# A change to a kernel

A Trainium2 kernel in Tile for eight cores. Each change is traced through the code before it is run; then its result is given, and at the end why.

## The inputs

From the reference program:

~~~python
kernel_name = 'mk_xattn_ffn_d1_seqx_r2_9a55a3'
~~~

The reference program's inputs, by name, type and shape, before any split over the cores:

~~~text
x: bfloat16 [2, 2048, 512]
ctx_1024: bfloat16 [2, 77, 512]
L0_xattn_Wq: bfloat16 [512, 512]
L0_xattn_bq: bfloat16 [512]
L0_xattn_Wk: bfloat16 [512, 512]
L0_xattn_bk: bfloat16 [512]
L0_xattn_Wv: bfloat16 [512, 512]
L0_xattn_bv: bfloat16 [512]
L0_xattn_Wo: bfloat16 [512, 512]
L0_xattn_bo: bfloat16 [512]
L0_ffn_Wg: bfloat16 [512, 2048]
L0_ffn_bg: bfloat16 [2048]
L0_ffn_Wu: bfloat16 [512, 2048]
L0_ffn_bu: bfloat16 [2048]
L0_ffn_Wd: bfloat16 [2048, 512]
L0_ffn_bd: bfloat16 [512]
L0_ffn_Wq: bfloat16 [512, 512]
L0_ffn_keys: bfloat16 [4, 64, 2, 64]
L0_ffn_down_embed: bfloat16 [2048, 512]
L0_ffn_up_embed: bfloat16 [2048, 512]
~~~

## The kernel

This version passes the check below.

~~~python
from contextlib import ExitStack
import concourse.bass as bass
from concourse import mybir
BF = mybir.dt.bfloat16
F32 = mybir.dt.float32
I32 = mybir.dt.int32
U32 = mybir.dt.uint32
ALU = mybir.AluOpType
ACTF = mybir.ActivationFunctionType
AX = mybir.AxisListType
H = 16
E = 32
S = 77
D = 512
NT = 4
SCALE = E ** -0.5
def input_shard_spec():
    return {
        "x": ("core_a", ("core_b", "hbm"), None),
        "ctx_1024": ("core_a", None, None),
    }
def kernel(tc, ins, outs):
    nc = tc.nc
    out = outs[0]
    pe, dve, act, pool, sp = nc.tensor, nc.vector, nc.scalar, nc.gpsimd, nc.sync
    with ExitStack() as st:
        cst = st.enter_context(tc.tile_pool(name="cst", bufs=1))
        wk = st.enter_context(tc.tile_pool(name="wk", bufs=2))
        mid = st.enter_context(tc.tile_pool(name="mid", bufs=1))
        est = ExitStack()
        ear = est.enter_context(tc.tile_pool(name="ear", bufs=1))
        ps2 = st.enter_context(tc.tile_pool(name="ps2", bufs=2, space=bass.MemoryType.PSUM))
        ps1 = st.enter_context(tc.tile_pool(name="ps1", bufs=4, space=bass.MemoryType.PSUM))
        def w2():
            return ps2.tile([128, 2, 512], F32, name="w2", tag="w2")
        def w1(dt=F32):
            return ps1.tile([128, 512 if dt == F32 else 1024], dt, name="w1", tag="w1")
        x_sb = ear.tile([128, NT, D], BF, name="x_sb")
        for T in range(NT):
            sp.dma_start(out=x_sb[:, T, :], in_=ins["x"][0, T * 128:T * 128 + 128, :])
        ctx_sb = ear.tile([S, D], BF, name="ctx_sb")
        act.dma_start(out=ctx_sb[:], in_=ins["ctx_1024"][0, :, :])
        act.preload_act_table_set("natural_log_exp_and_others")
        def load_w(eng, key, kc, n, name, pool_=cst, parts=1):
            t = pool_.tile([128, kc, n], BF, name=name)
            src = ins[key][:, :].rearrange("(c p) n -> p c n", p=128)
            m = n // parts
            for i in range(parts):
                eng.dma_start(out=t[:, :, i * m:i * m + m], in_=src[:, :, i * m:i * m + m])
            return t
        def load_t(key, n, name, pool_=ear):
            t = pool_.tile([128, 4, n], BF, name=name)
            sp.dma_start(out=t[:], in_=ins[key][:, :], transpose=True)
            return t
        wqT = load_t("L0_xattn_Wq", D, "wqT")
        wkT = load_t("L0_xattn_Wk", D, "wkT")
        wvT = load_t("L0_xattn_Wv", D, "wvT")
        wfT = load_t("L0_ffn_Wq", D, "wfT")
        woT = load_t("L0_xattn_Wo", D, "woT")
        wg = load_w(sp, "L0_ffn_Wg", 4, 2048, "wg", parts=2)
        wu = load_w(sp, "L0_ffn_Wu", 4, 2048, "wu", parts=2)
        dnT = load_t("L0_ffn_down_embed", 2048, "dnT", cst)
        wd = load_w(sp, "L0_ffn_Wd", 16, D, "wd")
        up = load_w(sp, "L0_ffn_up_embed", 16, D, "up")
        ones = ear.tile([128, 512], BF, name="ones")
        dve.memset(ones[:], 1.0)
        ident = cst.tile([128, 128], BF, name="ident")
        dve.memset(ident[:], 1.0)
        pool.affine_select(out=ident[:], in_=ident[:], pattern=[[-1, 128]], compare_op=ALU.is_equal,
                           fill=0.0, base=0, channel_multiplier=1)
        kbd = ear.tile([128, 4, 4, S], BF, name="kbd")
        dve.memset(kbd[:], 0.0)
        eps = cst.tile([128, 1], F32, name="eps")
        dve.memset(eps[:], 1e-5)
        bias_n = ear.tile([36, 128], BF, name="bias_n")
        for key, o, n in (("L0_xattn_bq", 0, 4), ("L0_ffn_bg", 4, 16), ("L0_ffn_bu", 20, 16)):
            pool.dma_start(out=bias_n[o:o + n, :], in_=ins[key][:].rearrange("(c p) -> c p", p=128))
        keys_n = ear.tile([64, 2, 4, 64], BF, name="keys_n")
        for p in range(2):
            pool.dma_start(out=keys_n[:, p], in_=ins["L0_ffn_keys"][:, :, p, :].rearrange("h k n -> k h n"))
        gbd = ear.tile([128, 4, 128], BF, name="gbd")
        pool.memset(gbd[:], 0.0)
        rows = ear.tile([128, 3, D], BF, name="rows")
        pool.memset(rows[:], 0.0)
        e0 = ear.tile([128, 128], BF, name="e0")
        dve.memset(e0[:], 0.0)
        dve.memset(e0[0:1, :], 1.0)
        for i, key in enumerate(("L0_xattn_bk", "L0_xattn_bv", "L0_xattn_bo")):
            pool.dma_start(out=rows[0:1, i, :], in_=ins[key][:].unsqueeze(0))
        nm = ear.tile([128, NT, 4, 32], BF, name="nm")
        pool.memset(nm[:], 0.0)
        sel = ear.tile([128, 4, 4, S], BF, name="sel")
        pool.memset(sel[:], 1.0)
        pool.affine_select(out=sel[:], in_=sel[:], pattern=[[-32, 4], [-1, 4], [0, S]],
                           compare_op=ALU.is_equal, fill=0.0, base=0, channel_multiplier=1)
        bd_b = ear.tile([128, D], BF, name="bd_b")
        pool.dma_start(out=bd_b[:], in_=ins["L0_ffn_bd"][:].partition_broadcast(128))
        iota_f = wk.tile([128, 128], F32, name="iota_f", bufs=1)
        pool.iota(iota_f[:], pattern=[[1, 128]], base=0, channel_multiplier=0, allow_small_or_imprecise_dtypes=True)
        iota_b = cst.tile([128, 128], BF, name="iota_b")
        pool.tensor_copy(iota_b[:], iota_f[:])
        x1 = cst.tile([128, NT, D], F32, name="x1")
        xn = ear.tile([128, NT, D], BF, name="xn")
        xnT = ear.tile([128, 4, 512], BF, name="xnT")
        hT = cst.tile([128, 4, 512], BF, name="hT")
        hb = ear.tile([128, NT, D], BF, name="hb")
        ctxT = ear.tile([128, 4, S], BF, name="ctxT")
        qT = ear.tile([128, 4, 512], BF, name="qT")
        vv = ear.tile([S, D], BF, name="vv")
        G = cst.tile([128, 4, 512], BF, name="G")
        bias = cst.tile([128, 36], F32, name="bias")
        vc, ac_ = dve.tensor_copy, act.copy
        state = {}
        def stats(src, key):
            stt = wk.tile([128, 6], F32, name="bn6")
            dve.bn_stats(stt[:], src)
            mv = wk.tile([128, 2], F32, name="bn2", bufs=4)
            dve.bn_aggr(mv[:], stt[:])
            state[key] = mv
        def rstd(key):
            mv = state[key]
            rs = wk.tile([128, 1], F32, name="rstd", bufs=4)
            act.activation(rs[:], mv[:, 1:2], ACTF.Ln, bias=eps[:], scale=1.0)
            act.activation(rs[:], rs[:], ACTF.Exp, scale=-0.5)
            state[key] = mv, rs
        def norm(src, dst, key):
            mv, rs = state[key]
            dve.tensor_scalar(dst, src, mv[:, 0:1], rs[:], op0=ALU.subtract, op1=ALU.mult)
        def tr(src, key):
            pt = w1(BF)
            for dc in range(4):
                pe.transpose(pt[:, dc * 128:dc * 128 + 128], src[:, dc * 128:dc * 128 + 128], ident[:])
            state[key] = pt
        def tr_copy(dst, key, copy=None):
            (copy or ac_)(dst, state[key][:, 0:512].rearrange("p (c t) -> p c t", c=4))
        def queries(hf, oc, eng):
            pq = w1()
            c0 = hf * 256
            for dc in range(4):
                pe.matmul(pq[:, 0:256], wqT[:, dc, oc * 128:oc * 128 + 128], xnT[:, dc, c0:c0 + 256], start=dc == 0, stop=dc == 3)
            o = qT[:, oc, c0:c0 + 256]
            if eng is act:
                act.activation(o, pq[:, 0:256], ACTF.Identity, bias=bias[:, oc:oc + 1], scale=1.0)
            else:
                dve.tensor_scalar(o, pq[:, 0:256], bias[:, oc:oc + 1], None, op0=ALU.add)
        def queries2(o2):
            pq = w2()
            for j in range(2):
                oc = 2 * o2 + j
                for dc in range(4):
                    pe.matmul(pq[:, j, 0:256], wqT[:, dc, oc * 128:oc * 128 + 128], xnT[:, dc, 256:512], start=dc == 0, stop=dc == 3)
            for j in range(2):
                oc = 2 * o2 + j
                act.activation(qT[:, oc, 256:512], pq[:, j, 0:256], ACTF.Identity, bias=bias[:, oc:oc + 1], scale=1.0)
        def keys():
            pkv = [w1()[:, 0:2 * S].rearrange("p (c s) -> p c s", c=2) for _ in range(2)]
            for oc in range(4):
                o = pkv[oc // 2][:, oc % 2, :]
                for dc in range(4):
                    pe.matmul(o, wkT[:, dc, oc * 128:oc * 128 + 128], ctxT[:, dc, :], start=dc == 0, stop=False)
                pe.matmul(o, rows[:, 0, oc * 128:oc * 128 + 128], e0[:, 0:S], start=False, stop=True)
            for j in range(2):
                for g in range(4):
                    (ac_, vc)[j](kbd[32 * g:32 * g + 32, 2 * j:2 * j + 2, g, :], pkv[j][32 * g:32 * g + 32])
        def warm(n):
            pw = w1()
            for _ in range(n):
                pe.matmul(pw[:], ones[:, 0:128], ones[:], start=True, stop=True)
        def values():
            pv = w1()
            for dc in range(4):
                pe.matmul(pv[0:S, :], ctxT[:, dc, :], wvT[:, dc, :], start=dc == 0, stop=False)
            pe.matmul(pv[0:S, :], e0[:, 0:S], rows[:, 1, :], start=False, stop=True)
            ac_(vv[:], pv[0:S, :])
        def row_max(T, ocs=range(4)):
            for oc in ocs:
                pm = w1()
                pe.matmul(pm[:, 0:4 * S], qT[:, oc, T * 128:T * 128 + 128], kbd[:, oc, :, :], start=True, stop=True)
                dve.tensor_reduce(nm[:, T, :, oc], pm[:, 0:4 * S].rearrange("p (g s) -> p g s", g=4),
                                  axis=AX.X, op=ALU.max, negate=True)
        def max_t(hf):
            pn = w1(BF)
            for i in range(2):
                pe.transpose(pn[:, i * 128:i * 128 + 128], nm[:, 2 * hf + i].rearrange("p g o -> p (g o)"), ident[:])
            nmT = ear.tile([128, 256], BF, name="nmT", bufs=2)
            dve.tensor_copy(nmT[:], pn[:, 0:256])
            PT = ear.tile([S, H, 256], BF, name="PT", bufs=2)
            atT = ear.tile([128, 4, 256], BF, name="atT", bufs=2)
            state["h", hf] = nmT, PT, atT
        def probs(hf, oc):
            nmT, PT, _ = state["h", hf]
            c0 = hf * 256
            pp = w2()
            ppv = pp[0:S].rearrange("p j (a t) -> p (j a) t", a=2)
            for g in range(4):
                pe.matmul(ppv[:, g, :], kbd[:, oc, g, :], qT[:, oc, c0:c0 + 256], start=True, stop=False)
                pe.matmul(ppv[:, g, :], sel[:, g, oc, :], nmT[:], start=False, stop=True)
            act.activation(PT[:, 4 * oc:4 * oc + 4, :], ppv, ACTF.Exp, scale=SCALE)
        def attend(hf, o2):
            _, PT, atT = state["h", hf]
            if hf:
                po = w2()
                pa, pz = po[:, 0, :], po[:, 1, :]
            else:
                pa, pz = w1()[:], w1()[:]
            for oc in (2 * o2, 2 * o2 + 1):
                c = (oc % 2) * 256
                for k in range(2):
                    for g in range(4):
                        h = 4 * oc + g
                        pe.matmul((pa, pz)[k][32 * g:32 * g + 32, c:c + 256], ones[0:S, 0:32] if k else vv[:, h * 32:h * 32 + 32],
                                  PT[:, h, :], start=True, stop=True, tile_position=(0, 32 * g))
            state["at", hf, o2] = pa, pz
        def inv(hf, o2):
            pa, pz = state["at", hf, o2]
            rs = wk.tile([128, 512], F32, name="rs")
            act.activation(rs[:], pz, ACTF.Ln)
            act.activation(rs[:], rs[:], ACTF.Exp, scale=-1.0)
            state["at", hf, o2] = pa, rs
        def scale(hf, o2):
            pa, rs = state["at", hf, o2]
            atT = state["h", hf][2]
            dve.tensor_tensor(atT[:, 2 * o2:2 * o2 + 2, :].rearrange("p c t -> p (c t)"), pa, rs[:], op=ALU.mult)
        def project(T, n=0):
            atT = state["h", T // 2][2]
            px = w1()
            for _ in range(n):
                pe.matmul(px[:], ones[:, 0:128], ones[:], start=True, stop=True)
            pe.matmul(px[:], ident[:], x_sb[:, T, :], start=True, stop=False)
            pe.matmul(px[:], e0[:], rows[:, 2, :], start=False, stop=False)
            for oc in range(4):
                pe.matmul(px[:], atT[:, oc, (T % 2) * 128:(T % 2) * 128 + 128], woT[:, oc, :], start=False, stop=oc == 3)
            state["px", T] = px[:]
        def fold_keys():
            pkk = w1(BF)
            for p in range(2):
                for hp in range(2):
                    c = p * 2 + hp
                    pe.transpose(pkk[:, c * 64:c * 64 + 64], keys_n[:, p, 2 * hp:2 * hp + 2, :].rearrange("k h n -> k (h n)"),
                                 ident[0:64, 0:64])
            for j in range(2):
                ac_(gbd[64 * j:64 * j + 64, :, 64 * j:64 * j + 64],
                    pkk[64 * j:64 * j + 64, 0:256].rearrange("p (c k) -> p c k", c=4))
        def fold(dc, copy):
            pg = w1()
            for c in range(4):
                pe.matmul(pg[:, c * 128:c * 128 + 128], wfT[:, c, dc * 128:dc * 128 + 128], gbd[:, c, :],
                          start=True, stop=True)
            copy(G[:, dc, :], pg[:])
        xT_ = lambda T: xnT[:, :, T * 128:T * 128 + 128]
        hT_ = lambda T: hT[:, :, T * 128:T * 128 + 128]
        def simil(T):
            psim = w1()
            for dc in range(4):
                pe.matmul(psim[:], hT[:, dc, T * 128:T * 128 + 128], G[:, dc, :], start=dc == 0, stop=dc == 3)
            sim = mid.tile([128, 512], F32, name="sim", bufs=NT)
            ac_(sim[:], psim[:])
            return sim
        pmlp = {}
        def mlp_mm(f, *halves):
            if f not in pmlp:
                if f % 2:
                    pmlp[f] = w1()[:], w1()[:]
                else:
                    pp = w2()
                    pmlp[f] = pp[:, 0, :], pp[:, 1, :]
            c0, n = (halves[0] * 256, 256 * len(halves))
            for j, w in enumerate((wg, wu)):
                for dc in range(4):
                    pe.matmul(pmlp[f][j][:, c0:c0 + n], w[:, dc, f * 128:f * 128 + 128], hT[:, dc, c0:c0 + n],
                              start=dc == 0, stop=dc == 3)
        px_ = lambda T: state["px", T]
        with tc.manual_schedule(engines={mybir.EngineType.PE, mybir.EngineType.Activation, mybir.EngineType.DVE}):
            warm(5)
            pt = w1(BF)
            for dc in range(4):
                pe.transpose(pt[:, dc * 128:dc * 128 + S], ctx_sb[:, dc * 128:dc * 128 + 128], ident[0:S, 0:S])
            ac_(ctxT[:], pt[:, 0:512].rearrange("p (c t) -> p c t", c=4)[:, :, 0:S])
            warm(4)
            for T in range(2):
                stats(x_sb[:, T, :], T + 10)
                rstd(T + 10)
            norm(x_sb[:, 0, :], xn[:, 0, :], 10)
            tr(xn[:, 0, :], 10)
            warm(2)
            stats(x_sb[:, 2, :], 12)
            tr_copy(xT_(0), 10)
            norm(x_sb[:, 1, :], xn[:, 1, :], 11)
            tr(xn[:, 1, :], 11)
            rstd(12)
            tr_copy(xT_(1), 11)
            bias_p = w1(BF)
            pe.transpose(bias_p[:, 0:36], bias_n[:], ident[0:36, 0:36])
            warm(2)
            ac_(bias[:], bias_p[:, 0:36])
            stats(x_sb[:, 3, :], 13)
            rstd(13)
            queries(0, 0, act)
            norm(x_sb[:, 2, :], xn[:, 2, :], 12)
            norm(x_sb[:, 3, :], xn[:, 3, :], 13)
            queries(0, 1, dve)
            tr(xn[:, 2, :], 12)
            queries(0, 2, act)
            tr(xn[:, 3, :], 13)
            queries(0, 3, dve)
            keys()
            tr_copy(xT_(2), 12)
            tr_copy(xT_(3), 13)
            row_max(0)
            queries2(0)
            row_max(1, (0, 1))
            values()
            row_max(1, (2, 3))
            queries2(1)
            fold_keys()
            max_t(0)
            fold(0, ac_)
            fold(1, ac_)
            probs(0, 0)
            row_max(2)
            probs(0, 1)
            row_max(3)
            probs(0, 2)
            probs(0, 3)
            attend(0, 0)
            inv(0, 0)
            max_t(1)
            attend(0, 1)
            inv(0, 1)
            scale(0, 0)
            scale(0, 1)
            probs(1, 0)
            probs(1, 1)
            project(0)
            project(1)
            stats(px_(0), 0)
            rstd(0)
            stats(px_(1), 1)
            rstd(1)
            probs(1, 2)
            probs(1, 3)
            norm(px_(0), hb[:, 0, :], 0)
            tr(hb[:, 0, :], 20)
            norm(px_(1), hb[:, 1, :], 1)
            tr(hb[:, 1, :], 21)
            vc(x1[:, 0, :], px_(0))
            vc(x1[:, 1, :], px_(1))
            tr_copy(hT_(0), 20, vc)
            tr_copy(hT_(1), 21, vc)
            fold(2, vc)
            fold(3, vc)
            attend(1, 0)
            inv(1, 0)
            attend(1, 1)
            inv(1, 1)
            sims = [simil(0), simil(1)]
            scale(1, 0)
            scale(1, 1)
            project(2)
            project(3)
            stats(px_(2), 2)
            rstd(2)
            norm(px_(2), hb[:, 2, :], 2)
            mlp_mm(0, 0)
            tr(hb[:, 2, :], 22)
            stats(px_(3), 3)
            rstd(3)
            norm(px_(3), hb[:, 3, :], 3)
            tr_copy(hT_(2), 22, vc)
            mlp_mm(1, 0)
            tr(hb[:, 3, :], 23)
            tr_copy(hT_(3), 23, vc)
            ac_(x1[:, 2, :], px_(2))
            ac_(x1[:, 3, :], px_(3))
        for T in range(NT):
            pool.tensor_tensor(x1[:, T, :], x1[:, T, :], bd_b[:], op=ALU.add)
        est.close()
        lat = st.enter_context(tc.tile_pool(name="lat", bufs=1, reuse_waits="tile"))
        Rt = []
        for i in range(2):
            r = lat.tile([128, 32, 4, 16], BF, name=f"R{i}")
            pool.memset(r[:], 0.0)
            Rt.append(r)
        CT = lat.tile([128, 16, 512], BF, name="CT")
        def topk(T, sim, v8, i8, s8, k8):
            t = T % 2
            for j in range(8):
                dve.max(v8[:, t, j, :], sim[:, j * 64:j * 64 + 64])
                dve.max_index(i8[:, t, j, :], v8[:, t, j, :], sim[:, j * 64:j * 64 + 64])
            alls = wk.tile([128, 4, 8, 8], F32, name="alls")
            dve.tensor_tensor(alls[:], v8[:, t, 0:4, :].unsqueeze(3).to_broadcast([128, 4, 8, 8]),
                              v8[:, t, 4:8, :].unsqueeze(2).to_broadcast([128, 4, 8, 8]), op=ALU.add)
            for h in range(4):
                a64 = alls[:, h].rearrange("p a b -> p (a b)")
                dve.max(s8[:, t, h, :], a64)
                dve.max_index(k8[:, t, h, :], s8[:, t, h, :], a64)
        def picks(v8, i8, s8, k8):
            NH = 8
            N = NH * 8
            tmp = lambda shape, dt, name: mid.tile(shape, dt, name=name, bufs=1)
            s8f = s8[:].rearrange("p t h k -> p (t h) k")
            e8 = tmp([128, NH, 8], F32, "e8")
            dve.tensor_tensor(e8[:], s8f, s8f[:, :, 0:1].to_broadcast([128, NH, 8]), op=ALU.subtract)
            act.activation(e8[:], e8[:], ACTF.Exp)
            z8 = tmp([128, NH, 1], F32, "z8")
            dve.tensor_reduce(z8[:, :, 0], e8[:], axis=AX.X, op=ALU.add)
            dve.reciprocal(z8[:], z8[:])
            w8 = tmp([128, N], F32, "w8")
            dve.tensor_tensor(w8[:].rearrange("p (n k) -> p n k", k=8), e8[:], z8[:].to_broadcast([128, NH, 8]),
                              op=ALU.mult)
            i8f = tmp([128, 2, 8, 8], BF, "i8f")
            dve.tensor_copy(i8f[:], i8[:])
            gat = []
            for half in range(2):
                ai = tmp([128, N], U32, f"ai{half}")
                k8f = k8[:].rearrange("p t h k -> p (t h k)")
                if half == 0:
                    dve.tensor_scalar(ai[:], k8f, 3, None, op0=ALU.logical_shift_right)
                else:
                    dve.tensor_scalar(ai[:], k8f, 7, None, op0=ALU.bitwise_and)
                af = tmp([128, N], BF, f"af{half}")
                dve.tensor_copy(af[:], ai[:])
                oh = tmp([128, N, 8], BF, f"oh{half}")
                dve.tensor_tensor(oh[:], af[:].unsqueeze(2).to_broadcast([128, N, 8]),
                                  iota_b[:, 0:8].unsqueeze(1).to_broadcast([128, N, 8]), op=ALU.is_equal)
                for t in range(2):
                    o = oh[:, t * 32:t * 32 + 32, :].rearrange("p (h k) a -> p h k a", h=4)
                    dve.tensor_tensor(o, o, i8f[:, t, 4 * half:4 * half + 4, :].unsqueeze(2).to_broadcast([128, 4, 8, 8]),
                                      op=ALU.mult)
                g = tmp([128, N], F32, f"g{half}")
                dve.tensor_reduce(g[:], oh[:], axis=AX.X, op=ALU.add)
                gat.append(g)
            idx = tmp([128, N], F32, "idx")
            dve.scalar_tensor_tensor(idx[:], gat[0][:], 64.0, gat[1][:], op0=ALU.mult, op1=ALU.add)
            idi = tmp([128, N], I32, "idi")
            dve.tensor_scalar(idi[:], idx[:], 2047.0, None, op0=ALU.min)
            idT = tmp([128, N], I32, "idT")
            dve.transpose(idT[:], idi[:])
            wT = tmp([128, N], F32, "wT")
            dve.transpose(wT[:], w8[:])
            vi = tmp([128, N], I32, "vi")
            dve.tensor_scalar(vi[:], idT[:], 127, None, op0=ALU.bitwise_and)
            ci = tmp([128, N], I32, "ci")
            dve.tensor_scalar(ci[:], idT[:], 7, None, op0=ALU.logical_shift_right)
            v2 = lat.tile([128, N, 2], BF, name="v2", bufs=2)
            dve.tensor_copy(v2[:], vi[:].unsqueeze(2).to_broadcast([128, N, 2]))
            c2 = lat.tile([128, N, 2], BF, name="c2", bufs=2)
            dve.tensor_copy(c2[:], ci[:].unsqueeze(2).to_broadcast([128, N, 2]))
            wb = lat.tile([128, N], BF, name="wb", bufs=2)
            dve.tensor_copy(wb[:], wT[:])
            return v2, c2, wb
        def onehots(T, v2, c2, wb):
            t = T % 2
            L = lat.tile([128, 32, 64, 2], BF, name="L", bufs=2)
            dve.tensor_tensor(L[:], iota_b[:].rearrange("p (v o) -> p v o", o=2).unsqueeze(1).to_broadcast([128, 32, 64, 2]),
                              v2[:, t * 32:t * 32 + 32, :].unsqueeze(2).to_broadcast([128, 32, 64, 2]), op=ALU.is_equal)
            oc = wk.tile([128, 32, 8, 2], BF, name="oc")
            dve.tensor_tensor(oc[:], iota_b[:, 0:16].rearrange("p (v o) -> p v o", o=2).unsqueeze(1).to_broadcast([128, 32, 8, 2]),
                              c2[:, t * 32:t * 32 + 32, :].unsqueeze(2).to_broadcast([128, 32, 8, 2]), op=ALU.is_equal)
            R = Rt[T % 2]
            for q in range(4):
                p0 = 32 * q
                pool.tensor_tensor(R[p0:p0 + 32, :, q, :], oc[p0:p0 + 32].rearrange("p g a o -> p g (a o)"),
                                   wb[p0:p0 + 32, t * 32:t * 32 + 32].unsqueeze(2).to_broadcast([32, 32, 16]), op=ALU.mult)
            return L, R
        def combine(T, L, R):
            for half in range(2):
                pc = w2()
                pcv = pc[:].rearrange("p a (g u) -> p (a g) u", u=64)
                for gg in range(16):
                    g = half * 16 + gg
                    pe.matmul(pcv[:, gg, :], L[:, g].rearrange("p v o -> p (v o)"), R[:, g].rearrange("p q c -> p (q c)"),
                              start=True, stop=True)
                pr = pcv.rearrange("p g (q c) -> p q c g", q=4)
                for q in range(4):
                    t0 = T * 128 + q * 32 + half * 16
                    act.copy(CT[:, :, t0:t0 + 16], pr[:, q])
        def route(hf):
            v8 = mid.tile([128, 2, 8, 8], F32, name="v8", bufs=2)
            i8 = mid.tile([128, 2, 8, 8], U32, name="i8", bufs=2)
            s8 = mid.tile([128, 2, 4, 8], F32, name="s8", bufs=2)
            k8 = mid.tile([128, 2, 4, 8], U32, name="k8", bufs=2)
            for T in (2 * hf, 2 * hf + 1):
                topk(T, sims[T], v8, i8, s8, k8)
            return picks(v8, i8, s8, k8)
        hm = lat.tile([128, 16, 512], BF, name="hm")
        def mlp(f):
            mlp_mm(f, *((1,) if f < 2 else (0, 1)))
            pg, pu = pmlp[f]
            sg = wk.tile([128, 512], BF, name="sg", bufs=3)
            act.activation(sg[:], pg, ACTF.Silu, bias=bias[:, 4 + f:5 + f], scale=1.0)
            ub = wk.tile([128, 512], BF, name="ub", bufs=3)
            act.activation(ub[:], pu, ACTF.Identity, bias=bias[:, 20 + f:21 + f], scale=1.0)
            dve.tensor_tensor(hm[:, f, :], ub[:], sg[:], op=ALU.mult)
        hs = lat.tile([128, 16, 512], BF, name="hs")
        def expert(c):
            pp = w2()
            for j in range(2):
                for dc in range(4):
                    pe.matmul(pp[:, j, :], dnT[:, dc, (c + j) * 128:(c + j) * 128 + 128], hT[:, dc, :],
                              start=dc == 0, stop=dc == 3)
            act.activation(hs[:, c:c + 2, :], pp[:], ACTF.Silu)
        def weigh(T):
            t0 = T * 128
            dve.tensor_tensor(hs[:, :, t0:t0 + 128], hs[:, :, t0:t0 + 128], CT[:, :, t0:t0 + 128], op=ALU.mult)
        y = lat.tile([128, NT, D], BF, name="y")
        py = {}
        def down(T, part, d0, n):
            if part == 0:
                py[T, d0] = w1()
            a, w = ((hm, wd), (hs, up))[part]
            for f in range(16):
                pe.matmul(py[T, d0][:, 0:n], a[:, f, T * 128:T * 128 + 128], w[:, f, d0:d0 + n],
                          start=part == 0 and f == 0, stop=part == 1 and f == 15)
            if part:
                dve.tensor_tensor(y[:, T, d0:d0 + n], py[T, d0][:, 0:n], x1[:, T, d0:d0 + n], op=ALU.add)
        lr = {}
        with tc.manual_schedule(engines={mybir.EngineType.PE, mybir.EngineType.Activation}):
            for f in range(16):
                mlp(f)
                if f in (1, 2):
                    sims.append(simil(f + 1))
                if f == 4:
                    pk_ = route(0)
                    lr[0] = onehots(0, *pk_)
                    lr[1] = onehots(1, *pk_)
                if f == 10:
                    combine(0, *lr[0])
                if f == 12:
                    combine(1, *lr[1])
            for c in range(0, 16, 2):
                expert(c)
                if c == 4:
                    pk_ = route(1)
                    lr[2] = onehots(2, *pk_)
                    lr[3] = onehots(3, *pk_)
            weigh(0)
            weigh(1)
            down(0, 0, 0, D)
            combine(2, *lr[2])
            down(0, 1, 0, D)
            down(1, 0, 0, D)
            combine(3, *lr[3])
            down(1, 1, 0, D)
            weigh(2)
            weigh(3)
        ev = [cst.tile([128, 2, 8 * D], BF, name="evA", tag="dnT"), cst.tile([128, 2, 8 * D], BF, name="evB", tag="wg")]
        ov = out[:, :, :].flatten_outer_dims().rearrange("(r t p) d -> p r t d", r=8, p=128)
        pieces = [(T, 0, D) for T in range(NT - 1)] + [(NT - 1, 0, 256), (NT - 1, 256, 256)]
        with tc.collective(replica_groups=[list(range(8))], shared_outs=[ev[0][:], ev[1][:]], sems=len(pieces)) as cc:
            dst = []
            for i, (T, d0, n) in enumerate(pieces):
                if T > 1:
                    down(T, 0, d0, n)
                    down(T, 1, d0, n)
                yy = y[:, T, d0:d0 + n]
                e = ev[T // 2][:, T % 2, 8 * d0:8 * d0 + 8 * n].rearrange("p (r d) -> p r d", r=8)
                cc.remote_dma_broadcast_einops(e, yy, remote_sem=cc.sems[i], repeat="R p f -> S p R f")
                dst.append(e)
            for i, (T, d0, n) in enumerate(pieces):
                cc.wait_inc(cc.sems[i], 16, acquire=[dst[i]])
                for r0 in (0, 4):
                    (sp if r0 else act).dma_start(out=ov[:, r0:r0 + 4, T, d0:d0 + n], in_=dst[i][:, r0:r0 + 4])
~~~

## The check

Each version is built for the chip and then run in the instruction-level simulator with its race detector on. The run must end, and the outputs must be finite and agree with the reference within bounds. A version can fail by a data race, a semaphore race, a deadlock, NaN or inf, wrong values, a read of memory that it has not written, or a refusal by the build. The simulator fills memory that was never written with NaN and refuses most reads of bytes that still belong to an earlier tile. Tile gives a tile its slot at its first write; tiles of one tag take their slots in the order in which the code first writes them, while other ready work may be reordered; a deadlock over slots is found when the kernel is built.

## Change 1, to the kernel above

~~~diff
--- before.py
+++ after.py
@@ -1,6 +1,7 @@
 from contextlib import ExitStack
 import concourse.bass as bass
 from concourse import mybir
+from concourse.libnrt import PhysicalAddress, get_dma_mask_from_physical, logical_to_physical_core_id
 BF = mybir.dt.bfloat16
 F32 = mybir.dt.float32
 I32 = mybir.dt.int32
@@ -547,17 +548,26 @@
         ev = [cst.tile([128, 2, 8 * D], BF, name="evA", tag="dnT"), cst.tile([128, 2, 8 * D], BF, name="evB", tag="wg")]
         ov = out[:, :, :].flatten_outer_dims().rearrange("(r t p) d -> p r t d", r=8, p=128)
         pieces = [(T, 0, D) for T in range(NT - 1)] + [(NT - 1, 0, 256), (NT - 1, 256, 256)]
+        dst = [ev[T // 2][:, T % 2, 8 * d0:8 * d0 + 8 * n].rearrange("p (r d) -> p r d", r=8) for T, d0, n in pieces]
+        for T, d0, n in pieces:
+            if T > 1:
+                down(T, 0, d0, n)
+                down(T, 1, d0, n)
         with tc.collective(replica_groups=[list(range(8))], shared_outs=[ev[0][:], ev[1][:]], sems=len(pieces)) as cc:
-            dst = []
+            for arm in tc.SwitchCoreId([mybir.EngineType.Pool], n=256):
+                r = arm.logical % 8
+                phys = [logical_to_physical_core_id(arm.logical - r + k, arm.node_id_4, trn_type="TRN2") for k in range(8)]
+                mask = [get_dma_mask_from_physical(phys[k], phys[0]) for k in range(8)]
+                root = PhysicalAddress.from_phys(phys[0], node_id=arm.node_id_4)
+                if r == 0:
+                    cc.wait_entry_barrier(synchronizes=[ev[0][:], ev[1][:]])
+                for i, (T, d0, n) in enumerate(pieces):
+                    if r:
+                        cc.remote_dma(dst[i][:, r], y[:, T, d0:d0 + n], remote_sem=cc.sems[i], pid=root.pnc,
+                                      routing_id=root.rid, dma_engine_mask=mask[r])
+                    else:
+                        cc.wait_inc(cc.sems[i], sum(bin(mask[k]).count("1") for k in range(1, 8)), acquire=[dst[i]])
             for i, (T, d0, n) in enumerate(pieces):
-                if T > 1:
-                    down(T, 0, d0, n)
-                    down(T, 1, d0, n)
-                yy = y[:, T, d0:d0 + n]
-                e = ev[T // 2][:, T % 2, 8 * d0:8 * d0 + 8 * n].rearrange("p (r d) -> p r d", r=8)
-                cc.remote_dma_broadcast_einops(e, yy, remote_sem=cc.sems[i], repeat="R p f -> S p R f")
-                dst.append(e)
-            for i, (T, d0, n) in enumerate(pieces):
-                cc.wait_inc(cc.sems[i], 16, acquire=[dst[i]])
-                for r0 in (0, 4):
-                    (sp if r0 else act).dma_start(out=ov[:, r0:r0 + 4, T, d0:d0 + n], in_=dst[i][:, r0:r0 + 4])
+                act.dma_start(out=ov[:, 0, T, d0:d0 + n], in_=y[:, T, d0:d0 + n])
+                for j, (r0, r1) in enumerate(((1, 4), (4, 8))):
+                    (sp, act)[j].dma_start(out=ov[:, r0:r1, T, d0:d0 + n], in_=dst[i][:, r0:r1])
~~~

### Trace

1. The diff, hunk by hunk.
- Import: adds `PhysicalAddress`, `get_dma_mask_from_physical` and `logical_to_physical_core_id`.
- `dst`: built before the collective, as five views of `ev[0]` (tag `dnT`) and `ev[1]` (tag `wg`).
- `down`: the calls for T = 2 and 3 move ahead of `tc.collective`. They touch PSUM tag `w1`, then `y`.
- Exchange: the broadcast from every core becomes a Pool switch on core id. Ranks 1 to 7 send to rank 0, and rank 0 waits on `cc.sems[i]`.
- Output: `ov[:, 0]` is now read from local `y`. `ov[:, 1:4]` and `ov[:, 4:8]` are read from `dst[i]`, on all cores. The wait ahead of these reads leaves the common code and stays only in the `r == 0` arm.

2. Shapes of `dst`. For piece 0 (T=0, d0=0, n=512) the view is `ev[0][:, 0, 0:4096]`, split as r=8, d=512. For piece 2 it is `ev[1][:, 0, 0:4096]`. Piece 3 takes `ev[1][:, 1, 0:2048]` and piece 4 takes `ev[1][:, 1, 2048:4096]`, both with d=256. A sender's `dst[i][:, r]` is [128, 512] or [128, 256] bf16, which equals `y[:, T, d0:d0 + n]`. No two pieces or ranks share bytes. Each `ev` tile needs 2*4096*2 = 16384 bytes per partition, and the `dnT` and `wg` tiles need 4*2048*2 = 16384. No space grows.

3. The moved `down` calls. Does a moved call use a tile too early? Down 2 takes one `w1` tile, 16 matmuls from `hm`/`wd`, then 16 from `hs`/`up`, and the Vector add writes `y[:, 2, 0:512]`. Pieces 3 and 4 do the same for 256 columns each. Part 0 has `start` only at f=0 and part 1 has `stop` at f=15, so each is one accumulation group in its own bank. Four `w1` buffers serve a tile whose last reader is the add. `weigh(2)` and `weigh(3)` were issued before and write the `hs` columns read here. These calls read neither `dnT` nor `wg`, so they do not hold the receive slots. This closes.

4. Old readers of the receive slots. `wg` is last read by `mlp_mm` and `dnT` by `expert`. A remote write arriving before those finish on rank 0 would be a race. The `r == 0` arm has `cc.wait_entry_barrier(synchronizes=[ev[0][:], ev[1][:]])`, and `shared_outs` names both tiles. Whether `cc.remote_dma` on ranks 1 to 7 waits for that barrier by itself is not printed, so no finding rests on it.

5. Semaphore counts. Passing code: each core waits for 16 per piece from a broadcast by eight cores, which is consistent with two increments per sender. Here rank 0 waits for the sum of bits in `mask[1]` to `mask[7]`, and sender r uses exactly `dma_engine_mask=mask[r]`. With two bits per mask the sum is 14 from seven senders. Piece i has its own `cc.sems[i]`, so no piece fills another's count. The Trainium skill's DMA page says the SDMA engines finish independently and only the full count means the data has landed; the wait asks for every sender's engines. Helper results are not printed, but sender and waiter use the same formula.

6. Rank 0, trip by trip. For i=0, ranks 1 to 7 write `dst[0][:, 1]` to `dst[0][:, 7]`. Rank 0 waits with `acquire=[dst[0]]`, then sp reads 1:4 and act reads 4:8. Column 0 is never sent and never read, because `ov[:, 0]` comes from `y`. Pieces 2 and 4 follow the same pattern. Every byte read on rank 0 was written, and the eight row groups come out in rank order.

7. Rank 3, same loop. Its arm takes `if r:`, so it issues five remote writes into the root's memory and no `wait_inc`. Who writes rank 3's own `dst[0][:, 1:8]`? Every remote write carries `pid=root.pnc`, which is always `phys[0]`. No local instruction writes `ev`. So no byte of `ev` on rank 3 is ever written under that name.

8. Does rank 3 read it? The output loop stands outside the switch: `(sp, act)[j].dma_start(out=ov[:, r0:r1, T, d0:d0 + n], in_=dst[i][:, r0:r1])`. It has no test on rank, so rank 3 reads `ev[0][:, 0, 512:4096]` for i=0. Those slots last held `dnT` and `wg` weights. That is a read of bytes of an earlier tile, or of a new tile never written. Timing cannot supply the missing writes, and the same holds on ranks 1 to 7.

9. Could it be harmless? The layout suggests that only rank 0's output is meant to count, since other ranks also put their own `y` into `ov[:, 0]`. Which cores' outputs are compared is not printed. Even so, the read itself happens during the run on seven cores, and the check refuses such reads whatever the output is used for. Only if `shared_outs` or the acquire traced in the other arm marks the bytes as written would it slip through, and no printed line shows that.

10. Weighing. Space, PSUM groups, and the root's count and data all close. The certain fault is the unconditional read of `dst` on ranks 1 to 7, met at the first output DMA after the switch. Wrong values on those cores would only follow if the read were allowed. The forecast is a refused read of unwritten or stale bytes, with some chance that the root-only design is accepted.

Verdict before the run: it reads memory that it has not written, or goes out of bounds (chance of passing: 35 in 100).

### Result

The version read memory that it had not written, or went out of bounds.

~~~text
concourse.bass_interp.WorkerFailure: Worker process crashed during simulation: 4 (exit code 1), 5 (exit code 1), 7 (exit code 1)
Worker 4 raised RuntimeError: Attempt to read data for sbuf tensor evA_1559 (id: 180) accessed memory that's potentially conflicting with
- dnT_136 (line 53, id: 15)
(The other workers' errors are in this exception's `raised`, and on stderr.)
~~~

## Trying a fix

Steps 7 and 8 found this fault. On worker 4, the output loop reads `evA` through `dst[0]`, whose slot (tag `dnT`) still holds `dnT_136` because every send targets `phys[0]`. The read belongs in the `r == 0` arm; `dst[2]` to `dst[4]` need the same.

~~~diff
--- before.py
+++ after.py
@@ -568,6 +568,5 @@
                     else:
                         cc.wait_inc(cc.sems[i], sum(bin(mask[k]).count("1") for k in range(1, 8)), acquire=[dst[i]])
+                        pool.dma_start(out=ov[:, 1:8, T, d0:d0 + n], in_=dst[i][:, 1:8])
             for i, (T, d0, n) in enumerate(pieces):
                 act.dma_start(out=ov[:, 0, T, d0:d0 + n], in_=y[:, T, d0:d0 + n])
-                for j, (r0, r1) in enumerate(((1, 4), (4, 8))):
-                    (sp, act)[j].dma_start(out=ov[:, r0:r1, T, d0:d0 + n], in_=dst[i][:, r0:r1])
~~~

Only the root now reads `dst`, after its arm's count, and the copy runs on Pool, the one engine the switch covers. Columns 1 to 7 and the local column 0 still fill all eight row groups there. The other cores leave seven groups unwritten, which fails if their outputs are compared; that is the main risk. The mask counts and the root's entry barrier, hidden until now, are the second. Chance of passing: 48 in 100.

The patched version passed the check.

The run confirms that the read of `dst` on cores that receive nothing was the fault; it was not run on a chip. The patch cures it. It gives up the split of these output copies over `sp` and `act`, now on Pool. On ranks 1 to 7 seven row groups stay unwritten and `ov[:, 0]` takes the local `y`; the pass suggests that these are not compared. The text before the patch names only `dst[0]` and "`dst[2]` to `dst[4]`"; `dst[1]`, a view of `evA`, needed the move too, and the patch moves it.

## Why change 1 failed

The deciding rule, from the code and the message, is that the bytes read from a tile reusing a slot must have been written under that tile's name on each core that reads them, since the simulator refuses most reads of bytes that still belong to an earlier tile. A read after the join waits for the largest count over the arms, but padding a count on ranks 1 to 7 delivers no bytes. Before the change, `remote_dma_broadcast_einops` pushed to all eight cores, each waiting for 16. The failing version was not run on a chip; by the code it would likely copy stale weights into those rows.

The trace in hindsight. The forecast was right. One detail of step 10 is false: the first output DMA after the switch reads `y`, and the first read of `dst` is the DMA after it. Steps 7 and 8 decided it. The recount holds: five remote writes per sender, columns 512 to 4096 read for piece 0, and 16384 bytes per partition in old and new tiles. Step 4 left open whether senders wait for the entry barrier. The patched version keeps those sends and the detector reported no race, but no run shows which line gives that order. Step 5's two bits per mask is an assumption, stated as such; the patched version passed with the same mask formula. The failing result settles step 9's doubt: neither `shared_outs` nor the root arm's `acquire` counts as a write on other ranks. That only rank 0's output is compared follows likely from the patched version, which leaves seven of the eight row groups unwritten elsewhere.

To carry over. When an all-core broadcast becomes a send to one root, check each later read of the receive buffer on the cores that no longer receive. A wait or a declared output does not write a reused slot.
